# A change to a kernel

A Trainium2 kernel in raw Bass. Each change is traced through the code before it is run; then its result is given, and at the end why.

## The inputs

From the reference program:

~~~python
kernel_name = 'mk_lm_tower_d2_tok_ids768_r4_847d4d'
~~~

The reference program's inputs, by name, type and shape:

~~~text
x: int32 [64, 128]
itok_BS_0_255: int32 [64, 128]
mask_BS_i1_0: int32 [64, 128]
itok_BS_0_511: int32 [64, 128]
L0_tok_word_table: float32 [7500, 192]
L0_tok_demo_table: float32 [64, 192]
L0_tok_posi_table: float32 [128, 192]
L0_tok_seg_table: float32 [2, 192]
L0_tok_ln_gamma: float32 [192]
L0_tok_ln_beta: float32 [192]
L0_attn_Wqkv_w: float32 [576, 192]
L0_attn_Wqkv_b: float32 [576]
L0_attn_Wproj_w: float32 [192, 192]
L0_attn_Wproj_b: float32 [192]
L0_ffn_gate_w: float32 [192, 4]
L0_ffn_gate_b: float32 [4]
L0_ffn_gate_center: float32 [4]
L0_ffn_w1: float32 [4, 192, 768]
L0_ffn_b1: float32 [4, 768]
L0_ffn_w2: float32 [4, 768, 192]
L0_ffn_b2: float32 [4, 192]
L1_attn_W_in: float32 [768, 192]
L1_attn_conv_w: float32 [384, 4]
L1_attn_conv_b: float32 [384]
L1_attn_W_xproj: float32 [44, 384]
L1_attn_W_dt: float32 [384, 12]
L1_attn_b_dt: float32 [384]
L1_attn_A_log: float32 [384, 16]
L1_attn_D_param: float32 [384]
L1_attn_W_out: float32 [192, 384]
L1_ffn_router_w: float32 [192, 8]
L1_ffn_router_b: float32 [8]
L1_ffn_w1: float32 [8, 192, 768]
L1_ffn_b1: float32 [8, 768]
L1_ffn_w2: float32 [8, 768, 192]
L1_ffn_b2: float32 [8, 192]
~~~

## The kernel

This version passes the check below. Parts that the changes do not touch are left out, as marked.

~~~python
from contextlib import ExitStack
import concourse.bass as bass
from concourse import mybir
ALU = mybir.AluOpType
ACT = mybir.ActivationFunctionType
AX = mybir.AxisListType.X
F32 = mybir.dt.float32
BF16 = mybir.dt.bfloat16
I32 = mybir.dt.int32
U32 = mybir.dt.uint32
P = 128
B = 64
C = 192
CR = C - P
G = 4
NG = B // G
TOK = G * P
HEADS, HD = 12, 16
RG = 4
HC = HEADS // RG
HID = 768
HK = HID // P
E0, E1 = 4, 8
BIG = 1.0e10
class Phase(ExitStack):
    def __init__(self, nc):
        super().__init__()
        self.nc, self.sems = nc, []
# ... lines 29 to 34 stand in the diff
            starts = [n for n in nums if n - 1 not in nums]
            ends = [n + 1 for n in nums if n + 1 not in nums]
            with self.nc.Block() as block:
                @block.gpsimd
                def _(pool):
                    for a, b in zip(starts, ends):
                        pool.sem_clear(range(a, b))
        return super().__exit__(*exc)
def stand_alone(eng, go):
    eng.sem_inc(go, 1)
class LayerNorm:
    def __init__(self, nc, ctx, name, eps, K):
        self.nc, self.eps, self.const, self.go = nc, eps, K.mhalf, K.go
        sb = lambda n, s: ctx.enter_context(nc.sbuf_tensor(f"{name}_{n}", s, F32))
        sem = lambda n: ctx.sem(f"{name}_{n}")
# ... lines 50 to 55 left out
    def stats(self, dve, g, src):
        for j in range(G):
            dve.bn_stats(self.bn[:, j, :], src(j)).then_inc(self.bn_done, 1)
        for j in range(G):
            dve.wait_ge(self.bn_done, g * G + j + 1)
            stand_alone(dve, self.go)
            dve.bn_aggr(self.mv[:, j, :], self.bn[:, j, :]).then_inc(self.mv_done, 1)
    def rstd(self, pool, g):
        pool.wait_ge(self.mv_done, g * G + G)
        stand_alone(pool, self.go)
        pool.tensor_scalar(self.ve[:, :], self.mv[:, :, 1], self.eps, None, ALU.add).then_inc(self.eps_done, 1)
        pool.wait_ge(self.eps_done, g + 1)
        pool.tensor_tensor(self.rs[:, :], self.ve[:, :], self.const[:, 0:G], ALU.pow).then_inc(self.rs_done, 1)
    def normalise(self, dve, g, src, dst, done):
        dve.wait_ge(self.rs_done, g + 1)
        for j in range(G):
            dve.tensor_scalar(dst(j), src(j), self.mv[:, j, 0:1], self.rs[:, j:j + 1],
                              ALU.subtract, ALU.mult).then_inc(done, 1)
def constants(nc, ctx, A):
    sb = lambda n, s, dt=F32: ctx.enter_context(nc.sbuf_tensor(n, s, dt))
    sem = lambda n: ctx.sem(n)
    K = type("Constants", (), {})()
    K.ident = sb("ident", [P, P])
    K.identb = sb("identb", [P, P], BF16)
# ... lines 80 to 85 stand in the diff
        def _(pool):
            pool.memset(K.ident[:, :], 0.0).then_inc(zeroed, 1)
            pool.memset(K.identb[:, :], 0.0).then_inc(zeroed, 1)
            pool.memset(K.mhalf[:, :], -0.5)
            pool.memset(K.ones[:, :], 1.0)
            pool.wait_ge(zeroed, 2)
            for t in (K.ident, K.identb):
                pool.affine_select(out=t[:, :], in_=t[:, :], compare_op=ALU.not_equal, fill=1.0, base=0,
                                   pattern=[[-1, P]], channel_multiplier=1)
    return K
def attention_phase(nc, A, H, bank, K, X):
    with Phase(nc) as ctx:
        sb = lambda n, s, dt=F32: ctx.enter_context(nc.sbuf_tensor(n, s, dt))
        sem = lambda n: ctx.sem(n)
# ... lines 100 to 110 left out
        idx = sb("idx", [P, G], I32)
# ... lines 112 to 119 left out
        zTa, zTb = sb("zTa", [P, TOK]), sb("zTb", [CR + 1, TOK])
        V = [sb(f"V{i}", [P, G, HEADS, 32]) for i in range(2)]
        qT = [sb(f"qT{i}", [P, HC, TOK]) for i in range(2)]
        NE = 4
        mx = sb("mx", [P, NE, HC])
        S = sb("S", [P, NE, HC, P])
        ST = sb("ST", [P, NE, HC, P])
        OT = sb("OT", [P, 2, HC, P])
        ri = sb("ri", [P, 2, HEADS])
        at = sb("at", [P, 2, C])
        aTa, aTb = sb("aTa", [P, 2, P]), sb("aTb", [CR + 1, 2, P])
        ln_e = LayerNorm(nc, ctx, "ln_e", 1e-12, K)
        ln_a = LayerNorm(nc, ctx, "ln_a", 1e-5, K)
        CUTS = 12
# ... lines 134 to 140 stand in the diff
        s_qps, s_q = sem("qps_ready"), sem("q_ready")
        s_sc, s_mx, s_sub, s_exp = sem("scores_ready"), sem("max_ready"), sem("sub_ready"), sem("exp_ready")
        s_pT, s_pTc, s_pv = sem("probsT_ready"), sem("probsT_copied"), sem("pv_ready")
        s_OT, s_O, s_V = sem("heads_copied"), sem("heads_back"), sem("V_cleared")
        s_ri, s_at, s_aT, s_aTc = sem("rowsum_inv"), sem("att_ready"), sem("attT_ready"), sem("attT_copied")
        s_pr, s_out = sem("proj_ready"), sem("res_ready")
        OB = (5, 2)
# ... lines 148 to 152 left out
            def _(pool):
                pool.memset(wqp_a[:, :], 0.0).then_inc(cleared, 1)
                pool.memset(wqp_b[:, :], 0.0).then_inc(cleared, 1)
                pool.memset(mask[:, :, :], 0.0).then_inc(cleared, 1)
                pool.iota(col_i[:, :], pattern=[[0, 2]], base=0, channel_multiplier=1).then_inc(cleared, 1)
                pool.wait_ge(cleared, 4)
                pool.affine_select(out=mask[:, :, :], in_=mask[:, :, :], compare_op=ALU.is_ge,
                                   fill=-4.0 * BIG, base=0, pattern=[[0, HC], [-1, P]], channel_multiplier=1).then_inc(cleared, 1)
                pool.wait_ge(cleared, 5)
                pool.iota(col_i[64:128, 1:2], pattern=[[0, 1]], base=0, channel_multiplier=1).then_inc(cleared, 1)
                pool.wait_ge(cleared, 6)
                pool.tensor_copy(col[:, :], col_i[:, :])
            @block.vector
            def _(dve):
                for v in V:
                    dve.memset(v[:, :, :, :], 0.0).then_inc(s_V, 1)
                dve.wait_ge(s_V, 2)
                for v in V:
                    dve.memset(v[:, :, :, HD:HD + 1], 1.0)
                dve.memset(zeros[:, :], 0.0).then_inc(s_zeros, 1)
                dve.memset(mul3[:, :], 3.0).then_inc(mul3_set, 1)
                dve.memset(zTb[CR:CR + 1, :], 1.0)
                dve.memset(aTb[CR:CR + 1, :, :], 1.0)
                dve.wait_ge(mul3_set, 1)
                dve.memset(mul3[64:66, :], 1.0)
# ... lines 178 to 198 left out
        with nc.Block() as block:
# ... lines 200 to 214 left out
            first = lambda g: isinstance(g, int) and g == 0
            def ids_front(sp, g):
                if not isinstance(g, int) or g > 0:
                    sp.wait_ge(s_onehot, g * 2)
                sl = bass.ds(g * TOK, TOK)
# ... lines 220 to 223 left out
            def _(sp):
                ids_front(sp, 0)
                sp.wait_ge(s_zeros, 1)
                rows = X.rearrange("(q p r) c -> q p (r c)", q=CUTS, p=P)
                for q in range(CUTS):
                    sp.dma_start(rows[q, :, :], zeros[:, :]).then_inc(s_clr, 16)
                with sp.Fori(1, NG) as g:
                    ids_front(sp, g)
                sp.wait_ge(s_clr, 16 * CUTS)
# ... lines 233 to 252 left out
            def _(pool):
                pool_front(pool, 0)
                with pool.Fori(1, NG) as g:
                    pool_front(pool, g)
            def dve_front(dve, g):
                later = not isinstance(g, int) or g > 0
# ... lines 259 to 307 left out
            def dve_residual(dve, g, j):
# ... lines 309 to 312 left out
                hs = H[:, bass.ds(g * G + j, 1), :]
# ... lines 314 to 324 left out
            def _(dve):
                for step in dve_front(dve, 0).values():
                    step()
                every_group(dve, dve_body)
# ... lines 329 to 383 left out
            def _(act):
                act_keep(act, 0)
                act_zT(act, 0)
                for k in range(HC + 2):
                    act_q(act, 0, 0, k)
                every_group(act, act_body)
            def pe_embed(pe, g):
                later = not isinstance(g, int) or g > 0
# ... lines 392 to 394 left out
                for b in range(2):
                    for j in (2 * b, 2 * b + 1):
                        o = bank[:, 6 + b, (j % 2) * C:(j % 2 + 1) * C]
                        sl = slice(j * P, (j + 1) * P)
                        pe.matmul(o, oh_p[:, sl], posi_t[:, :], start=True, stop=False)
                        mm = pe.matmul(o, oh_d[:, sl], ds_t[:, :], start=False, stop=True)
                    mm.then_inc(s_embps, 1)
            def pe_zT(pe, g):
                pe.wait_ge(s_z, g * G + G)
                pe.wait_ge(s_emb, g * 2 + 2)
                for j in range(G):
                    mm = pe.transpose(bank[:, 6, j * P:(j + 1) * P], z[:, j, 0:P], K.ident[:, :])
                mm.then_inc(s_zTps, 1)
                for j in range(G):
                    mm = pe.transpose(bank[0:CR, 7, j * P:(j + 1) * P], z[:, j, P:C], K.ident[:, :])
                mm.then_inc(s_zTps, 1)
            def pe_q(pe, g, k):
# ... lines 412 to 419 left out
                else:
                    for j in (2 * (k - HC), 2 * (k - HC) + 1):
                        o = bank[:, 6 + k % 2, (j % 2) * C:(j % 2 + 1) * C]
                        sl = slice(j * P, (j + 1) * P)
                        pe.matmul(o, zTa[:, sl], wq_a[:, :], start=True, stop=False)
                        mm = pe.matmul(o, zTb[:, sl], wq_b[:, :], start=False, stop=True)
                    mm.then_inc(s_qps, 1)
            def pe_scores(pe, g, u, i):
# ... lines 428 to 434 left out
                for c in range(HC):
                    q = qT[i][32 * r:32 * r + HD, c, j * P:(j + 1) * P]
                    mm = pe.matmul(bank[:, u % 2, c * P:(c + 1) * P], q, q, start=False, stop=(c == HC - 1))
                mm.then_inc(s_sc, 1)
            def pe_probsT(pe, g, u):
# ... lines 440 to 443 left out
                for c in range(HC):
                    mm = pe.transpose(bank[:, 3 + u % 2, c * P:(c + 1) * P], S[:, u % NE, c, :], K.ident[:, :])
                mm.then_inc(s_pT, 1)
            def pe_pv(pe, g, u, i):
# ... lines 448 to 454 left out
                for c in range(HC):
                    h = RG * c + r
                    mm = pe.matmul(bank[32 * r:32 * r + 32, OB[j % 2], c * P:(c + 1) * P], V[i][:, j, h, :], ST[:, u % NE, c, :],
# ... lines 458 to 460 left out
            def pe_O(pe, g, j):
                pe.wait_ge(s_OT, g * G + j + 1)
                for c in range(HC):
                    mm = pe.transpose(bank[:, OB[j % 2], c * P:(c + 1) * P], OT[:, j % 2, c, :], K.ident[:, :])
                mm.then_inc(s_O, 1)
            def pe_aT(pe, g, j):
                pe.wait_ge(s_at, g * G + j + 1)
                pe.transpose(bank[:, OB[j % 2], 0:P], at[:, j % 2, 0:P], K.ident[:, :])
                pe.transpose(bank[0:CR, OB[j % 2], P:2 * P], at[:, j % 2, P:C], K.ident[:, :]).then_inc(s_aT, 1)
# ... lines 470 to 493 left out
            def _(pe):
                pe_embed(pe, 0)
                pe_zT(pe, 0)
# ... lines 497 to 509 stand in the diff
            sb2 = lambda n, s, dt=F32: c2.enter_context(nc.sbuf_tensor(f"{name}_{n}", s, dt))
            Z = sb2("Z", [P, B, C])
# ... lines 512 to 531 stand in the diff
                for dst, src in ((gw_a[:, :], A[name + "_gate"][0:P, :]), (gw_b[0:CR, :], A[name + "_gate"][P:C, :]),
                                 (gw_b[CR:CR + 1, :], A[name + "_gate_b"])):
# ... lines 534 to 599 stand in the diff
        sem = lambda n: ctx.sem(f"{name}q_{n}")
        tri = sb("tri", [P, P])
        irow = sb("irow", [P, 64], I32)
        row = sb("row", [P, 64])
        prio, lim, cen = sb("prio", [P, E]), sb("lim", [P, NJ]), sb("cen", [P, E])
        keep = sb("keep", [P, E, B])
        m = sb("m", [P, 2, B])
        pm = sb("pm", [P, B])
        oh = sb("oh", [P, 2, E, B])
# ... lines 609 to 618 left out
        s_dif, s_exp, s_all, s_rank, s_step = sem("margin_ready"), sem("exp_ready"), sem("choice_ready"), sem("ranks_ready"), sem("dve_step")
        def over_e(x):
            return x.rearrange("p e t -> p t e")
        with nc.Block() as block:
            @block.gpsimd
            def _(pool):
                pool.memset(tri[:, :], 1.0).then_inc(s_tri, 1)
                pool.iota(irow[:, :], pattern=[[1, 64]], base=0, channel_multiplier=0).then_inc(s_tri, 1)
                pool.wait_ge(s_tri, 2)
                pool.affine_select(out=tri[:, :], in_=tri[:, :], compare_op=ALU.is_gt, fill=0.0, base=0,
                                   pattern=[[1, P]], channel_multiplier=-1).then_inc(s_row, 1)
                pool.tensor_copy(row[:, :], irow[:, :]).then_inc(s_row, 1)
            if center:
                @block.sync
                def _(sp):
                    sp.dma_start(cen[:, :], A[center].partition_broadcast(P)).then_inc(s_cen, 16)
            @block.scalar
            def _(act):
                if top == 2:
                    act.wait_ge(s_dif, 1)
                    act.activation(ew[:, :], posf[:, :], ACT.Exp).then_inc(s_exp, 1)
            @block.tensor
            def _(pe):
                pe.wait_ge(s_all, 1)
                pe.wait_ge(s_row, 2)
                a = Aall[:, :, :].rearrange("p e t -> p (e t)")
                pe.matmul(bank[:, 0, 0:E * B], tri[:, :], a, start=True, stop=True)
                pe.matmul(bank[:, 1, 0:E * B], K.ones[:, :], a, start=True, stop=True).then_inc(s_rank, 1)
            @block.vector
            def _(dve):
# ... lines 649 to 694 left out
                step(dve.tensor_tensor_scan(tincl[:, :], one[:, :], tiles[:, :], 0.0, ALU.mult, ALU.add))
                step(dve.tensor_tensor(tbase[:, :], tincl[:, :], tiles[:, :], ALU.subtract))
                step(dve.scalar_tensor_tensor(pos[:, :, :], tbase[:, :].unsqueeze(2).to_broadcast([P, E, B]), float(TOK),
                                              pos[:, :, :], ALU.mult, ALU.add))
                for k in range(top):
                    step(dve.tensor_tensor(tmp[:, :, :], oh[:, k, :, :], pos[:, :, :], ALU.mult))
                    step(dve.reduce_sum(posf[:, :], over_e(tmp[:, :, :]), AX))
                    step(dve.tensor_copy(pos_i[:, k, :], posf[:, :]))
                step(dve.tensor_tensor(exc[:, :, :], row[0:1, 0:NT].unsqueeze(2).to_broadcast([1, NT, E]),
# ... lines 704 to 717 stand in the diff
            if not isinstance(i, int) or i > 0:
                pool.wait_ge(s_sc[b], i * n_dma)
            pool.tensor_copy(idx[b][:, :, :], pos_i[:, :, bass.ds(g * G, G)]).then_inc(s_idx, 1)
            pool.wait_ge(s_idx, g + 1)
            pool.wait_ge(s_st, g + 1)
            pool.sem_inc(s_alone, 1)
            for j in range(G):
                for k in range(top):
                    pool.indirect_dma_start(X, bass.IndirectOffsetOnAxis(idx[b][:, k, j:j + 1].bitcast(U32), 0),
                                            st[b][:, j, :], None).then_inc(s_sc[b], 16)
        s_alone = sem("stand_alone")
        with nc.Block() as block:
            @block.scalar
            def _(act):
                def pair(i):
                    for b in range(2):
                        if not isinstance(i, int) or i > 0:
                            act.wait_ge(s_sc[b], i * n_dma)
                            act.sem_inc(s_alone, 1)
                        act.copy(st[b][:, :, :], Z[:, bass.ds(i * (2 * G) + b * G, G), :]).then_inc(s_st, 1)
                pair(0)
                with act.Fori(1, NG // 2) as i:
                    pair(i)
            @block.gpsimd
            def _(pool):
                for b in range(2):
                    scatter(pool, 0, b)
                with pool.Fori(1, NG // 2) as i:
                    for b in range(2):
                        scatter(pool, i, b)
                for b in range(2):
                    pool.wait_ge(s_sc[b], NG // 2 * n_dma)
def expert_tiles(nc, name, A, bank, K, NT, ex_i, X, Y):
    with Phase(nc) as ctx:
        sb = lambda n, s, dt=F32: ctx.enter_context(nc.sbuf_tensor(f"{name}t_{n}", s, dt))
        sem = lambda n: ctx.sem(f"{name}t_{n}")
        two = range(2)
        w1a, w1b = [sb(f"w1a{b}", [P, HID]) for b in two], [sb(f"w1b{b}", [CR + 1, HID]) for b in two]
        w2, b2 = [sb(f"w2{b}", [P, HK, C]) for b in two], [sb(f"b2{b}", [P, C]) for b in two]
        x = [sb(f"x{b}", [P, G, C]) for b in two]
# ... lines 758 to 764 stand in the diff
        Yv = Y.rearrange("(s p j) c -> p s (j c)", p=P, j=G)
        W1, B1, W2, B2 = (A[f"{name}_{n}"] for n in ("w1", "b1", "w2", "b2"))
        YB = (5, 6)
        def tiles(step):
            step(0, 0)
            step(0, 1)
            yield 1, NT // 2
            if NT % 2:
                step(NT // 2, 0)
# ... lines 774 to 778 left out
        with nc.Block() as block:
            @block.sync
            def _(sp):
                def load(i, b):
                    s = i * 2 + b
                    e = sp.value_load(ex_i[0:1, bass.ds(s, 1)], min_val=0, max_val=A[f"{name}_w1"].shape[0] - 1)
                    if not isinstance(i, int) or i > 0:
                        sp.wait_ge(s_xTps, s * 2 - 2)
                    sp.dma_start(x[b][:, :, :].rearrange("p j c -> p (j c)"),
                                 Xv[:, bass.ds(s, 1), :].rearrange("p s n -> p (s n)")).then_inc(s_x[b], 16)
                    if not isinstance(i, int) or i > 0:
                        sp.wait_ge(s_y, (s - 1) * G)
                    sp.dma_start(w1a[b][:, :], W1[bass.ds(e, 1), 0:P, :].rearrange("a k n -> k (a n)")).then_inc(s_w[b], 16)
                    sp.dma_start(w1b[b][0:CR, :], W1[bass.ds(e, 1), P:C, :].rearrange("a k n -> k (a n)")).then_inc(s_w[b], 16)
                    sp.dma_start(w1b[b][CR:CR + 1, :], B1[bass.ds(e, 1), :]).then_inc(s_w[b], 16)
                    sp.dma_start(w2[b][:, :, :], W2[bass.ds(e, 1), :, :].rearrange("a (m p) c -> p (a m) c", p=P)).then_inc(s_w[b], 16)
# ... lines 795 to 797 left out
            def _(pool):
                def store(i, b):
                    s = i * 2 + b
                    pool.wait_ge(s_y, s * G + G)
                    pool.dma_start(Yv[:, bass.ds(s, 1), :].rearrange("p s n -> p (s n)"),
                                   y[b][:, :, :].rearrange("p j c -> p (j c)")).then_inc(s_yout[b], 16)
                run(pool, store)
                for b in two:
                    pool.wait_ge(s_yout[b], 16 * ((NT + 1 - b) // 2))
# ... lines 807 to 842 left out
            def _(act):
                def gelus(i, b):
                    s = i * 2 + b
                    if not isinstance(i, int) or i > 0:
                        act.wait_ge(s_yps, s * G - G)
                    for m in range(HK):
                        act.wait_ge(s_h, s * HK + m + 1)
                        act.activation(h[b][:, m, :], bank[:, 2 + m % 3, :], ACT.Gelu).then_inc(s_gelu, 1)
                run(act, gelus)
            @block.tensor
            def _(pe):
                def transposes(i, b):
                    s = i * 2 + b
                    pe.wait_ge(s_x[b], i * 16 + 16)
                    if not (isinstance(i, int) and i == 0 and b == 0):
                        pe.wait_ge(s_xT, s * 2)
                    for j in range(G):
                        mm = pe.transpose(bank[:, 0, j * P:(j + 1) * P], x[b][:, j, 0:P], K.ident[:, :])
                    mm.then_inc(s_xTps, 1)
                    for j in range(G):
                        mm = pe.transpose(bank[0:CR, 1, j * P:(j + 1) * P], x[b][:, j, P:C], K.ident[:, :])
                    mm.then_inc(s_xTps, 1)
                def first(i, b):
# ... lines 866 to 875 left out
                def second(i, b):
                    s = i * 2 + b
                    pe.wait_ge(s_gelu, s * HK + HK)
                    for j in range(G):
                        if j >= 2 or not (isinstance(i, int) and i == 0 and b == 0):
                            pe.wait_ge(s_y, s * G + j - 1)
                        for m in range(HK):
                            mm = pe.matmul(bank[:, YB[j % 2], 0:C], h[b][:, m, j * P:(j + 1) * P], w2[b][:, m, :],
                                           start=(m == 0), stop=(m == HK - 1))
                        mm.then_inc(s_yps, 1)
# ... lines 886 to 890 left out
                with pe.Fori(1, NT // 2) as i:
# ... lines 892 to 894 left out
                    first(i, 0)
                    transposes(i, 1)
                    second(i, 0)
                first(NT // 2 - 1, 1)
                if NT % 2:
                    transposes(NT // 2, 0)
                second(NT // 2 - 1, 1)
# ... lines 902 to 918 stand in the diff
                    g = i * 2 + b
                    if not isinstance(i, int) or i > 0:
                        pool.wait_ge(s_add, (g - 1) * adds)
                    pool.tensor_copy(idx[b][:, :, :], pos_i[:, :, bass.ds(g * G, G)]).then_inc(s_idx, 1)
                    pool.wait_ge(s_idx, g + 1)
                    pool.sem_inc(s_alone, 1)
                    for j in range(G):
                        for k in range(top):
                            pool.indirect_dma_start(yg[b][:, j, k, :], None, Y,
                                                    bass.IndirectOffsetOnAxis(idx[b][:, k, j:j + 1].bitcast(U32), 0)).then_inc(s_g[b], 16)
# ... lines 929 to 934 left out
            def _(dve):
                def add(i, b):
                    g = i * 2 + b
                    dve.wait_ge(s_g[b], i * n_dma + n_dma)
                    if top == 1:
                        hs = H[:, bass.ds(g * G, G), :]
                        dve.tensor_tensor(hs, hs, yg[b][:, :, 0, :], ALU.add).then_inc(s_add, 1)
                        return
                    for k in range(top):
                        for j in range(G):
                            hs = H[:, bass.ds(g * G + j, 1), :].rearrange("p a c -> p (a c)")
                            if k:
                                dve.wait_ge(s_add, g * adds + j + 1)
                            dve.scalar_tensor_tensor(hs, yg[b][:, j, k, :], wgt[:, k, bass.ds(g * G + j, 1)], hs,
                                                     ALU.mult, ALU.add).then_inc(s_add, 1)
                for b in range(2):
                    add(0, b)
# ... lines 952 to 958 stand in the diff
        two = range(2)
        DC, NS, TAPS, R = 3, 16, 4, 12
        BC = 2 * NS
        MID, LO, HI, DT = 0, BC, 2 * BC, 3 * BC
# ... lines 963 to 965 left out
        win_a, win_b = sb("win_a", [P, 2 * DC * P]), sb("win_b", [CR, 2 * DC * P])
        cw, cb = sb("cw", [P, DC, TAPS]), sb("cb", [P, DC])
        wx, wdt = sb("wx", [P, DC, DT + R]), sb("wdt", [DT + R, DC * P])
        bdt, Ac, Dp = sb("bdt", [P, DC]), sb("Ac", [P, DC, NS]), sb("Dp", [P, DC])
        wo = sb("wo", [P, DC, C])
        zTa, zTb = sb("zTa", [P, TOK]), sb("zTb", [CR, TOK])
        xp = sb("xp", [P, DC, G, PW])
# ... lines 973 to 978 stand in the diff
        parts = [sb(f"parts{d}", [DT, TOK], BF16) for d in two]
        r = sb("r", [P, DC, TOK])
        dt = [sb(f"dt{d}", [P, DC, TOK]) for d in two]
        u = [sb(f"u{d}", [P, DC, TOK]) for d in two]
        e, w1 = dt, u
        gz = sb("gz", [P, DC, TOK])
        ys = sb("ys", [P, DC, TOK])
        Bs = [sb(f"Bs{b}", [P, TOK]) for b in two]
        dA = [sb(f"dA{b}", [P, FL + 1]) for b in two]
        dBx = [sb(f"dBx{b}", [P, FL + 1]) for b in two]
        h = [sb(f"h{b}", [P, FL + 1]) for b in two]
        NPR = 4
        pr = [sb(f"pr{b}", [P, DC, TOK]) for b in range(NPR)]
        ln = LayerNorm(nc, ctx, "m_ln", 1e-5, K)
        loaded, cleared, s_Ac = sem("loaded"), sem("cleared"), sem("A_ready")
        s_z, s_zTps, s_zT = sem("z_ready"), sem("zTps_ready"), sem("zT_ready")
        s_xps, s_xp, s_zps, s_zc, s_gz = sem("xps_ready"), sem("xp_ready"), sem("zps_ready"), sem("z_copied"), sem("gate_ready")
        s_cvps, s_cv, s_xc, s_pjps, s_part = (sem(n) for n in ("convps_ready", "conv_ready", "xc_ready", "pjps_ready", "part_steps"))
        s_pdt, s_rem, s_lo = sem("pdt_ready"), sem("rem_ready"), sem("lo_ready")
# ... lines 998 to 1003 stand in the diff
        def data(t):
            return t[:, 0:FL].rearrange("p (c b t) -> p c b t", c=DC, b=G)[:, :, :, 1:L1]
        def seqs(t):
            return t[:, :, :].rearrange("p c (b t) -> p c b t", b=G)
        with nc.Block() as block:
            @block.sync
            def _(sp):
# ... lines 1011 to 1020 left out
                ):
                    sp.dma_start(dst, src).then_inc(loaded, 16)
            @block.scalar
            def _(act):
                act.wait_ge(loaded, 16 * 13)
                act.activation(Ac[:, :, :], Ac[:, :, :], ACT.Exp).then_inc(s_Ac, 1)
            @block.vector
            def _(dve):
                for b in two:
                    dve.memset(dA[b][:, :], 0.0)
                    dve.memset(dBx[b][:, :], 0.0)
                dve.memset(xp[:, :, :, :], 0.0)
                dve.wait_ge(loaded, 16 * 13)
                for c in range(DC):
                    for k in range(TAPS):
                        dve.tensor_scalar(dg[:, c, k, :], K.ident[:, :], cw[:, c, k:k + 1], None, ALU.mult)
                dve.wait_ge(s_Ac, 1)
                dve.tensor_scalar(Ac[:, :, :], Ac[:, :, :], -1.0, None, ALU.mult)
            @block.gpsimd
            def _(pool):
                pool.memset(E3[:, :], 0.0).then_inc(s_dg, 1)
                for i, o in enumerate((MID, LO, HI)):
                    pool.wait_ge(s_dg, i + 1)
                    pool.affine_select(out=E3[o:o + BC, :], in_=E3[o:o + BC, :], compare_op=ALU.not_equal, fill=1.0,
                                       base=0, pattern=[[-1, BC]], channel_multiplier=1).then_inc(s_dg, 1)
        def chain(g, d, norm=True, first=False):
            q = g * 2 + d
            static = isinstance(g, int)
            gl = g + d
            hh = lambda j: H[:, bass.ds(gl * G + j, 1), :].rearrange("p a c -> p (a c)")
            def pe_conv(pe, c):
# ... lines 1052 to 1059 left out
                for k in range(TAPS):
                    o = k if d == 0 else 2 * (TAPS - 1) - k
                    mm = pe.matmul(bank[:, 7 - c % 2, :], dg[:, c, k, :], xp[:, c, :, o:o + P], start=(k == 0), stop=(k == TAPS - 1))
# ... lines 1063 to 1075 left out
            def pe_proj(pe):
                pe.wait_ge(s_xc, q + 1)
                for c in range(DC):
                    mm = pe.matmul(bank[0:DT + R, 6, :], wx[:, c, :], xc[d][:, c, :], start=(c == 0), stop=(c == DC - 1))
# ... lines 1080 to 1115 left out
            def act_e(act):
# ... lines 1117 to 1122 left out
                act.activation(w1[d][:, :, :], e[d][:, :, :], ACT.Identity, bias=K.ones[:, 0:1]).then_inc(s_w1, 1)
# ... lines 1124 to 1127 left out
            def pool_er(pool):
                pool.wait_ge(s_e, q + 1)
                pool.tensor_tensor(r[:, :, :], r[:, :, :], e[d][:, :, :], ALU.add).then_inc(s_er, 1)
            def dve_dt(dve):
                dve.wait_ge(s_ln, q + 1)
                dve.scalar_tensor_tensor(w1[d][:, :, :], w1[d][:, :, :], -1.0, dt[d][:, :, :], ALU.add, ALU.subtract).then_inc(s_nc, 1)
                dve.wait_ge(s_nc, q + 1)
                dve.wait_ge(s_er, q + 1)
                dve.tensor_tensor(dt[d][:, :, :], r[:, :, :], w1[d][:, :, :], ALU.subtract).then_inc(s_sp, 1)
# ... lines 1137 to 1145 stand in the diff
                if not first:
                    pe.wait_ge(s_abs, (q + 1) * 2 * DC)
                for j in range(G):
                    mm = pe.transpose(bank[:, 6, j * P:(j + 1) * P], z[:, j, 0:P], K.ident[:, :])
                mm.then_inc(s_zTps, 1)
                for j in range(G):
                    mm = pe.transpose(bank[0:CR, 7, j * P:(j + 1) * P], z[:, j, P:C], K.ident[:, :])
                mm.then_inc(s_zTps, 1)
            def act_zT(act):
                if not first:
                    act.wait_ge(s_zps, gl * DC)
                act.wait_ge(s_zTps, gl * 2 + 1)
                act.copy(zTa[:, :], bank[:, 6, :]).then_inc(s_zT, 1)
                act.wait_ge(s_zTps, gl * 2 + 2)
                act.copy(zTb[:, :], bank[0:CR, 7, :]).then_inc(s_zT, 1)
            def pe_in(pe, c):
                s_ps, s_used = (s_xps, s_xp) if d == 0 else (s_zps, s_zc)
                if c == 0:
                    pe.wait_ge(s_zT, g * 2 + 2)
# ... lines 1165 to 1171 left out
                pe.matmul(o, win_b[:, m], zTb[:, :], start=False, stop=True).then_inc(s_ps, 1)
            def act_in(act, c):
                v = bank[:, 6 + c % 2, :]
                if d == 0:
# ... lines 1176 to 1178 left out
                    act.copy(xp[:, c, :, TAPS - 1:TAPS - 1 + P], v.rearrange("p (b t) -> p b t", b=G)).then_inc(s_xp, 1)
                else:
# ... lines 1181 to 1183 left out
                    act.copy(gz[:, c, :], v).then_inc(s_zc, 1)
            def pool_xs(pool):
                pool.wait_ge(s_xc, q + 1)
                if not static or g > 0:
                    pool.wait_ge(s_ops, g * 2)
                pool.tensor_tensor(ys[:, :, :], xc[0][:, :, :], xc[1][:, :, :], ALU.add).then_inc(s_xs, 1)
            W = {"pe": [], "act": [], "dve": [], "pool": []}
            def put(eng, unit, f, *a):
# ... lines 1192 to 1198 stand in the diff
            if d == 0:
                put("act", 0, act_zT)
            put("pe", 0, pe_in, 0); put("pe", 0, pe_in, 1)
            put("act", 2, act_in, 0); put("act", 2, act_in, 1)
            put("pe", 2, pe_in, 2); put("pe", 3, pe_conv, 0)
            put("act", 4, act_in, 2); put("act", 5, act_conv, 0)
            put("pe", 4, pe_conv, 1); put("pe", 5, pe_conv, 2)
            put("act", 6, act_conv, 1); put("act", 7, act_conv, 2); put("act", 7, act_xc)
# ... lines 1207 to 1249 left out
        def pe_sum(pe, g, d, n):
# ... lines 1251 to 1254 left out
            for c in range(DC):
                mm = pe.matmul(bank[:, c, :], K.ident[:, :], pr[n % NPR][:, c, :], start=(d == 0 and n == 0),
# ... lines 1257 to 1308 left out
        def pe_out(pe, g):
            pe.wait_ge(s_gy, g + 1)
            for j in range(G):
                for c in range(DC):
                    mm = pe.matmul(bank[:, j // 2, (j % 2) * C:(j % 2 + 1) * C], ys[:, c, j * P:(j + 1) * P],
# ... lines 1314 to 1316 left out
        def dve_out(dve, g):
            for b in two:
                dve.wait_ge(s_ops, g * 2 + b + 1)
                hs = H[:, bass.ds(g * G + 2 * b, 2), :]
# ... lines 1321 to 1375 left out
            def _(act):
                def main(act, g, d, n, end, prepare):
                    act_decay(act, g, d, n)
                    if not (end and n >= NS - 1):
                        act_B(act, *ahead(g, d, n, 1))
                    prepare()
                program(act, "act", main, lambda act: act_B(act, 0, 0, 0), nothing)
            @block.gpsimd
            def _(pool):
                def main(pool, g, d, n, end, prepare):
                    if n not in BY_DVE:
                        make_dBx(pool, g, d, n, s_dBx)
                    prepare()
                program(pool, "pool", main, nothing, nothing)
# ... lines 1390 to 1409 left out
def tower(nc, A, out, upto=4):
    with Phase(nc) as ctx:
        H = ctx.enter_context(nc.sbuf_tensor("H", [P, B, C], F32))
        bank = ctx.enter_context(nc.psum_tensor("bank", [P, 8, 512], F32))
        K = constants(nc, ctx, A)
        slots = (2 * B * P // TOK + E1 - 1) * TOK
        X = nc.dram_tensor("slots_x", (slots, C), F32).ap()
# ... lines 1417 to 1427 stand in the diff
            def _(sp):
                sp.dma_start(out.rearrange("(t p) c -> p t c", p=P), H[:, :, :]).then_inc(stored, 16)
                sp.wait_ge(stored, 16)
def layout(inputs):
# ... lines 1432 to 1457 left out
    A = {n: nc.dram_tensor(n, a.shape, mybir.dt.from_np(a.dtype), kind="ExternalInput").ap() for n, a in arrays.items()}
# ... lines 1459 to 1462 left out
~~~

## The check

Each version is built for the chip and then run in the instruction-level simulator with its race detector on. The run must end, and the outputs must be finite and agree with the reference within bounds. A version can fail by a data race, a semaphore race, a deadlock, NaN or inf, wrong values, a read of memory that it has not written, or a refusal by the build. The simulator fills memory that was never written with NaN and refuses most reads of bytes that still belong to an earlier tile.

## Change 1, to the kernel above

~~~diff
--- before.py
+++ after.py
@@ -29,6 +29,8 @@
     def sem(self, name):
         self.sems.append(self.enter_context(self.nc.semaphore(name)))
         return self.sems[-1]
+    def software(self, K, n):
+        return [K.software.pop() for _ in range(n)]
     def __exit__(self, *exc):
         if exc[0] is None and self.sems:
             nums = sorted(s.num for s in self.sems)
@@ -80,6 +82,7 @@
     K.mhalf = sb("mhalf", [P, G])
     K.ones = sb("ones", [P, P])
     K.go = sem("stand_alone")
+    K.software = [sem(f"software_dma{b}") for b in range(12)]
     zeroed, made = sem("const_zeroed"), sem("const_made")
     with nc.Block() as block:
         @block.gpsimd
@@ -134,7 +137,7 @@
         zeros = sb("zeros", [P, X.shape[0] // (P * CUTS) * C])
         s_zeros, s_clr = sem("zeros_set"), sem("slots_cleared")
         loaded, cleared, mul3_set = sem("a_loaded"), sem("a_cleared"), sem("mul3_set")
-        s_ids, s_idx, s_word = sem("ids_in"), sem("idx_ready"), sem("word_in")
+        s_ids, s_idx, s_word = sem("ids_in"), sem("idx_ready"), *ctx.software(K, 1)
         s_onehot, s_embps, s_emb = sem("onehot_ready"), sem("embps_ready"), sem("emb_ready")
         s_xn, s_gam, s_h1, s_h1kept = sem("xn_ready"), sem("gamma_done"), sem("h1_ready"), sem("h1_kept")
         s_z, s_zTps, s_zT = sem("z_ready"), sem("zTps_ready"), sem("zT_ready")
@@ -497,13 +500,17 @@
                 for k in range(HC + 2):
                     pe_q(pe, 0, k)
                 every_group(pe, pe_body)
-def expert_phase(nc, name, A, H, bank, K, E, top, center, X, Y):
-    NT = top * B * P // TOK + E - 1
+def expert_tiles_of(E, top):
+    return top * B * P // TOK + E - 1
+def expert_phase(nc, name, A, H, bank, K, E, top, center, X, Y, pos_i=None, out=None):
+    NT = expert_tiles_of(E, top)
     NJ = B * P // TOK
     with Phase(nc) as ctx:
         sb = lambda n, s, dt=F32: ctx.enter_context(nc.sbuf_tensor(f"{name}_{n}", s, dt))
         sem = lambda n: ctx.sem(f"{name}_{n}")
-        pos_i = sb("pos_i", [P, top, B], I32)
+        fetch = pos_i is None
+        if fetch:
+            pos_i = sb("pos_i", [P, top, B], I32)
         wgt = sb("wgt", [P, top, B])
         ex_i = sb("ex_i", [1, NT], I32)
         with Phase(nc) as c2:
@@ -512,20 +519,31 @@
             L = sb2("L", [P, E, B])
             router_pass(nc, name, A, H, bank, K, E, Z, L)
             routing(nc, name, A, bank, K, E, top, center, NT, NJ, L, pos_i, wgt, ex_i)
-            scatter_rows(nc, name, top, Z, pos_i, X)
+            scatter_rows(nc, name, K, top, Z, pos_i, X)
         X, Y = X[0:NT * TOK, :], Y[0:NT * TOK, :]
         expert_tiles(nc, name, A, bank, K, NT, ex_i, X, Y)
-        combine(nc, name, H, top, pos_i, wgt, Y)
+        if fetch:
+            combine(nc, name, K, H, top, pos_i, wgt, Y, out)
 def router_pass(nc, name, A, H, bank, K, E, Z, L):
     with Phase(nc) as ctx:
         sb = lambda n, s, dt=F32: ctx.enter_context(nc.sbuf_tensor(f"{name}r_{n}", s, dt))
         sem = lambda n: ctx.sem(f"{name}r_{n}")
+        two = range(2)
         gw_a, gw_b = sb("gw_a", [P, E]), sb("gw_b", [CR + 1, E])
-        z = sb("z", [P, G, C])
-        zTa, zTb = sb("zTa", [P, TOK]), sb("zTb", [CR + 1, TOK])
-        ln = LayerNorm(nc, ctx, name + "_ln", 1e-5, K)
+        z = [sb(f"z{b}", [P, G, C]) for b in two]
+        zTa, zTb = [sb(f"zTa{b}", [P, TOK]) for b in two], [sb(f"zTb{b}", [CR + 1, TOK]) for b in two]
+        lgT = [sb(f"lgT{b}", [E, TOK]) for b in two]
+        ln = [LayerNorm(nc, ctx, f"{name}_ln{b}", 1e-5, K) for b in two]
         loaded, ones = sem("loaded"), sem("ones")
         s_z, s_kept, s_zTps, s_zT, s_lg, s_L = (sem(n) for n in ("z_ready", "z_kept", "zTps_ready", "zT_ready", "logits_ready", "logits_kept"))
+        s_lT = sem("logitsT_ready")
+        s_lTc = sem("logitsT_copied")
+        PAIRS = NG // 2
+        def pairs(eng, body):
+            body(0, True, False)
+            with eng.Fori(1, PAIRS - 1) as i:
+                body(i, False, False)
+            body(PAIRS - 1, False, True)
         with nc.Block() as block:
             @block.sync
             def _(sp):
@@ -534,66 +552,102 @@
                     sp.dma_start(dst, src).then_inc(loaded, 16)
             @block.gpsimd
             def _(pool):
-                ln.rstd(pool, 0)
-                with pool.Fori(1, NG) as g:
-                    ln.rstd(pool, g)
-            def dve_step(dve, g):
-                later = not isinstance(g, int) or g > 0
-                h = lambda j: H[:, bass.ds(g * G + j, 1), :].rearrange("p a c -> p (a c)")
-                ln.stats(dve, g, h)
-                if later:
-                    dve.wait_ge(s_zTps, g * 2)
-                    dve.wait_ge(s_kept, g)
-                ln.normalise(dve, g, h, lambda j: z[:, j, :], s_z)
+                def body(i, first, last):
+                    for b in two:
+                        ln[b].rstd(pool, i)
+                pairs(pool, body)
             @block.vector
             def _(dve):
-                dve.memset(zTb[CR:CR + 1, :], 1.0).then_inc(ones, 1)
-                dve_step(dve, 0)
-                with dve.Fori(1, NG) as g:
-                    dve_step(dve, g)
-            def act_step(act, g):
-                act.wait_ge(s_z, g * G + G)
-                act.copy(Z[:, bass.ds(g * G, G), :], z[:, :, :]).then_inc(s_kept, 1)
-                if not isinstance(g, int) or g > 0:
-                    act.wait_ge(s_lg, g)
-                act.wait_ge(s_zTps, g * 2 + 1)
-                act.copy(zTa[:, :], bank[:, 0, :]).then_inc(s_zT, 1)
-                act.wait_ge(s_zTps, g * 2 + 2)
-                act.copy(zTb[0:CR, :], bank[0:CR, 1, :]).then_inc(s_zT, 1)
-                act.wait_ge(s_lg, g + 1)
-                act.copy(L[:, :, bass.ds(g * G, G)], bank[:, 2, 0:G * E].rearrange("p (j e) -> p e j", j=G)).then_inc(s_L, 1)
+                def rows(i, b):
+                    return lambda j: H[:, bass.ds((i * 2 + b) * G + j, 1), :].rearrange("p a c -> p (a c)")
+                def norm(i, b, first):
+                    g = i * 2 + b
+                    if not first:
+                        dve.wait_ge(s_zTps, (g - 1) * 2)
+                        dve.wait_ge(s_kept, g - 1)
+                    ln[b].normalise(dve, i, rows(i, b), lambda j: z[b][:, j, :], s_z)
+                def body(i, first, last):
+                    ln[1].stats(dve, i, rows(i, 1))
+                    norm(i, 0, first)
+                    if not last:
+                        ln[0].stats(dve, i + 1, rows(i + 1, 0))
+                    norm(i, 1, first)
+                for b in two:
+                    dve.memset(zTb[b][CR:CR + 1, :], 1.0).then_inc(ones, 1)
+                ln[0].stats(dve, 0, rows(0, 0))
+                pairs(dve, body)
             @block.scalar
             def _(act):
-                act_step(act, 0)
-                with act.Fori(1, NG) as g:
-                    act_step(act, g)
-            def pe_step(pe, g):
-                later = not isinstance(g, int) or g > 0
-                pe.wait_ge(s_z, g * G + G)
-                if later:
-                    pe.wait_ge(s_zT, g * 2)
-                for j in range(G):
-                    mm = pe.transpose(bank[:, 0, j * P:(j + 1) * P], z[:, j, 0:P], K.ident[:, :])
-                mm.then_inc(s_zTps, 1)
-                for j in range(G):
-                    mm = pe.transpose(bank[0:CR, 1, j * P:(j + 1) * P], z[:, j, P:C], K.ident[:, :])
-                mm.then_inc(s_zTps, 1)
-                pe.wait_ge(s_zT, g * 2 + 2)
-                if later:
-                    pe.wait_ge(s_L, g)
-                for j in range(G):
-                    sl = slice(j * P, (j + 1) * P)
-                    o = bank[:, 2, j * E:(j + 1) * E]
-                    pe.matmul(o, zTa[:, sl], gw_a[:, :], start=True, stop=False)
-                    mm = pe.matmul(o, zTb[:, sl], gw_b[:, :], start=False, stop=True)
-                mm.then_inc(s_lg, 1)
+                def zT(i, b, first):
+                    g = i * 2 + b
+                    act.wait_ge(s_z, g * G + G)
+                    act.copy(Z[:, bass.ds(g * G, G), :], z[b][:, :, :]).then_inc(s_kept, 1)
+                    if not first:
+                        act.wait_ge(s_lT, g - 1)
+                    act.wait_ge(s_zTps, g * 2 + 1)
+                    act.copy(zTa[b][:, :], bank[:, 3 * b, :]).then_inc(s_zT, 1)
+                    act.wait_ge(s_zTps, g * 2 + 2)
+                    act.copy(zTb[b][0:CR, :], bank[0:CR, 3 * b + 1, :]).then_inc(s_zT, 1)
+                def lT(i, b):
+                    act.wait_ge(s_lT, i * 2 + b + 1)
+                    act.copy(lgT[b][:, :], bank[0:E, 3 * b + 2, :]).then_inc(s_lTc, 1)
+                def keep(i, b):
+                    g = i * 2 + b
+                    act.wait_ge(s_lg, g + 1)
+                    act.copy(L[:, :, bass.ds(g * G, G)], bank[:, 3 * b + 2, 0:G * E].rearrange("p (j e) -> p e j", j=G)).then_inc(s_L, 1)
+                def body(i, first, last):
+                    zT(i, 0, first)
+                    if not first:
+                        lT(i - 1, 1)
+                        keep(i - 1, 0)
+                    zT(i, 1, first)
+                    lT(i, 0)
+                    if not first:
+                        keep(i - 1, 1)
+                pairs(act, body)
+                lT(PAIRS - 1, 1)
+                for b in two:
+                    keep(PAIRS - 1, b)
             @block.tensor
             def _(pe):
+                def transposes(i, b, first):
+                    g = i * 2 + b
+                    pe.wait_ge(s_z, g * G + G)
+                    if not first:
+                        pe.wait_ge(s_zT, (g - 1) * 2)
+                    for j in range(G):
+                        mm = pe.transpose(bank[:, 3 * b, j * P:(j + 1) * P], z[b][:, j, 0:P], K.ident[:, :])
+                    mm.then_inc(s_zTps, 1)
+                    for j in range(G):
+                        mm = pe.transpose(bank[0:CR, 3 * b + 1, j * P:(j + 1) * P], z[b][:, j, P:C], K.ident[:, :])
+                    mm.then_inc(s_zTps, 1)
+                def logits(i, b, first):
+                    g = i * 2 + b
+                    pe.wait_ge(s_zT, g * 2 + 2)
+                    if not first:
+                        pe.wait_ge(s_L, g - 1)
+                    pe.matmul(bank[0:E, 3 * b + 2, :], gw_a[:, :], zTa[b][:, :], start=True, stop=False)
+                    pe.matmul(bank[0:E, 3 * b + 2, :], gw_b[:, :], zTb[b][:, :], start=False, stop=True).then_inc(s_lT, 1)
+                def back(i, b):
+                    pe.wait_ge(s_lTc, i * 2 + b + 1)
+                    stand_alone(pe, K.go)
+                    for j in range(G):
+                        mm = pe.transpose(bank[:, 3 * b + 2, j * E:(j + 1) * E], lgT[b][:, j * P:(j + 1) * P], K.ident[0:E, 0:E])
+                    mm.then_inc(s_lg, 1)
+                def body(i, first, last):
+                    transposes(i, 1, first)
+                    if not first:
+                        back(i - 1, 1)
+                    logits(i, 0, first)
+                    if not last:
+                        transposes(i + 1, 0, False)
+                    back(i, 0)
+                    logits(i, 1, first)
                 pe.wait_ge(loaded, 48)
-                pe.wait_ge(ones, 1)
-                pe_step(pe, 0)
-                with pe.Fori(1, NG) as g:
-                    pe_step(pe, g)
+                pe.wait_ge(ones, 2)
+                transposes(0, 0, True)
+                pairs(pe, body)
+                back(PAIRS - 1, 1)
 def routing(nc, name, A, bank, K, E, top, center, NT, NJ, L, pos_i, wgt, ex_i):
     with Phase(nc) as ctx:
         sb = lambda n, s, dt=F32: ctx.enter_context(nc.sbuf_tensor(f"{name}q_{n}", s, dt))
@@ -704,14 +758,14 @@
                                        tincl[0:1, :].unsqueeze(1).to_broadcast([1, NT, E]), ALU.is_ge))
                 step(dve.reduce_sum(exf[:, :], exc[:, :, :], AX))
                 step(dve.tensor_scalar(ex_i[:, :], exf[:, :], float(E - 1), None, ALU.min))
-def scatter_rows(nc, name, top, Z, pos_i, X):
+def scatter_rows(nc, name, K, top, Z, pos_i, X):
     with Phase(nc) as ctx:
         sb = lambda n, s, dt=F32: ctx.enter_context(nc.sbuf_tensor(f"{name}s_{n}", s, dt))
         sem = lambda n: ctx.sem(f"{name}s_{n}")
         st = [sb(f"st{b}", [P, G, C]) for b in range(2)]
         idx = [sb(f"idx{b}", [P, top, G], I32) for b in range(2)]
         s_st, s_idx = sem("staged"), sem("idx_ready")
-        s_sc = [sem(f"scattered{b}") for b in range(2)]
+        s_sc = ctx.software(K, 2)
         n_dma = 16 * top * G
         def scatter(pool, i, b):
             g = i * 2 + b
@@ -758,7 +812,8 @@
         y = [sb(f"y{b}", [P, G, C]) for b in two]
         xTa, xTb = [sb(f"xTa{b}", [P, TOK]) for b in two], [sb(f"xTb{b}", [CR + 1, TOK]) for b in two]
         h = [sb(f"h{b}", [P, HK, TOK]) for b in two]
-        s_w, s_x, s_yout = ([sem(f"{n}{b}") for b in two] for n in ("w_in", "x_in", "y_stored"))
+        s_w, s_x = ([sem(f"{n}{b}") for b in two] for n in ("w_in", "x_in"))
+        s_yout = ctx.software(K, 2)
         s_ones, s_xTps, s_xT, s_h, s_gelu, s_yps, s_y = (
             sem(n) for n in ("ones", "xTps_ready", "xT_ready", "hidden_ready", "gelu_ready", "yps_ready", "y_ready"))
         Xv = X.rearrange("(s p j) c -> p s (j c)", p=P, j=G)
@@ -902,17 +957,26 @@
                 if NT % 2:
                     first(NT // 2, 0)
                     second(NT // 2, 0)
-def combine(nc, name, H, top, pos_i, wgt, Y):
+def combine(nc, name, K, H, top, pos_i, wgt, Y, out):
     with Phase(nc) as ctx:
         sb = lambda n, s, dt=F32: ctx.enter_context(nc.sbuf_tensor(f"{name}c_{n}", s, dt))
         sem = lambda n: ctx.sem(f"{name}c_{n}")
         yg = [sb(f"yg{b}", [P, G, top, C]) for b in range(2)]
         idx = [sb(f"idx{b}", [P, top, G], I32) for b in range(2)]
         s_idx, s_add, s_alone = sem("idx_ready"), sem("added"), sem("stand_alone")
-        s_g = [sem(f"gathered{b}") for b in range(2)]
+        s_g = ctx.software(K, 2)
         n_dma = 16 * top * G
         adds = 1 if top == 1 else top * G
+        stored = sem("stored")
+        rows = out.rearrange("(t p) c -> p t c", p=P)
         with nc.Block() as block:
+            @block.sync
+            def _(sp):
+                with sp.Fori(0, NG) as g:
+                    sp.wait_ge(s_add, g * adds + adds)
+                    part = bass.ds(g * G, G)
+                    sp.dma_start(rows[:, part, :], H[:, part, :]).then_inc(stored, 16)
+                sp.wait_ge(stored, 16 * NG)
             @block.gpsimd
             def _(pool):
                 def gather(i, b):
@@ -952,7 +1016,7 @@
                 with dve.Fori(1, NG // 2) as i:
                     for b in range(2):
                         add(i, b)
-def mamba_phase(nc, A, H, bank, K):
+def mamba_phase(nc, A, H, bank, K, pos_i, Y):
     with Phase(nc) as ctx:
         sb = lambda n, s, dt=F32: ctx.enter_context(nc.sbuf_tensor(f"m_{n}", s, dt))
         sem = lambda n: ctx.sem(f"m_{n}")
@@ -973,6 +1037,7 @@
         dg = sb("dg", [P, DC, TAPS, P])
         E3 = sb("E3", [DT, BC], BF16)
         z = sb("z", [P, G, C])
+        idx = sb("idx", [P, G], I32)
         xc = [sb(f"xc{d}", [P, DC, TOK]) for d in two]
         pdt = sb("pdt", [DT + R, TOK])
         rem = pdt[0:HI, :]
@@ -998,6 +1063,7 @@
         s_dtps, s_abs, s_e, s_w1, s_ln, s_nc, s_sp = (sem(n) for n in ("dtps_ready", "abs_ready", "e_ready", "e1_ready", "ln_ready", "corr_ready", "dt_ready"))
         s_er, s_dBv, s_dg = sem("r_plus_e_ready"), sem("dBx_by_dve"), sem("E3_steps")
         s_u, s_xs = sem("u_ready"), sem("xs_ready")
+        s_idx, s_got, s_added = sem("idx_ready"), *ctx.software(K, 1), sem("rows_added")
         s_Bps, s_B, s_Cps, s_dA, s_dBx, s_h, s_pr, s_red = (
             sem(n) for n in ("Bps_ready", "B_ready", "Cps_ready", "dA_ready", "dBx_ready", "h_ready", "readout_ready", "summed"))
         s_ys, s_gy, s_ops, s_out = sem("y_ready"), sem("gated_ready"), sem("outps_ready"), sem("res_ready")
@@ -1137,9 +1203,24 @@
             def dve_u(dve):
                 dve.wait_ge(s_sp, q + 1)
                 dve.tensor_tensor(u[d][:, :, :], dt[d][:, :, :], xc[d][:, :, :], ALU.mult).then_inc(s_u, 1)
+            def pool_rows(pool):
+                if not first:
+                    pool.wait_ge(s_zTps, gl * 2)
+                pool.tensor_copy(idx[:, :], pos_i[:, 0, bass.ds(gl * G, G)]).then_inc(s_idx, 1)
+                pool.wait_ge(s_idx, gl + 1)
+                stand_alone(pool, K.go)
+                for j in range(G):
+                    pool.indirect_dma_start(z[:, j, :], None, Y,
+                                            bass.IndirectOffsetOnAxis(idx[:, j:j + 1].bitcast(U32), 0)).then_inc(s_got, 16)
+            def dve_rows(dve):
+                hs = H[:, bass.ds(gl * G, G), :]
+                dve.wait_ge(s_got, (gl + 1) * 16 * G)
+                dve.tensor_tensor(hs, hs, z[:, :, :], ALU.add).then_inc(s_added, 1)
+            def dve_stats(dve):
+                dve.wait_ge(s_added, gl + 1)
+                stand_alone(dve, K.go)
+                ln.stats(dve, gl, hh)
             def dve_norm(dve):
-                if not first:
-                    dve.wait_ge(s_zTps, gl * 2)
                 ln.normalise(dve, gl, hh, lambda j: z[:, j, :], s_z)
             def pe_zT(pe):
                 pe.wait_ge(s_z, gl * G + G)
@@ -1192,7 +1273,9 @@
                 W[eng].append((unit, f, a))
             if norm and (d == 1 or first):
                 at = -8 if first else 8
-                put("dve", at, lambda dve: ln.stats(dve, gl, hh))
+                put("pool", -10 if first else 1, pool_rows)
+                put("dve", at - 1, dve_rows)
+                put("dve", at, dve_stats)
                 put("pool", at + 1, lambda pool: ln.rstd(pool, gl))
                 put("dve", at + 2, dve_norm)
                 put("pe", at + 6, pe_zT)
@@ -1417,11 +1500,13 @@
         Y = nc.dram_tensor("slots_y", (slots, C), F32).ap()
         attention_phase(nc, A, H, bank, K, X)
         if upto > 1:
-            expert_phase(nc, "f0", A, H, bank, K, E0, 1, "f0_center", X, Y)
-        if upto > 2:
-            mamba_phase(nc, A, H, bank, K)
+            with Phase(nc) as c2:
+                pos_i = c2.enter_context(nc.sbuf_tensor("f0_pos_i", [P, 1, B], I32))
+                expert_phase(nc, "f0", A, H, bank, K, E0, 1, "f0_center", X, Y, pos_i)
+                mamba_phase(nc, A, H, bank, K, pos_i, Y[0:expert_tiles_of(E0, 1) * TOK, :])
         if upto > 3:
-            expert_phase(nc, "f1", A, H, bank, K, E1, 2, None, X, Y)
+            expert_phase(nc, "f1", A, H, bank, K, E1, 2, None, X, Y, None, out)
+            return
         stored = ctx.sem("out_stored")
         with nc.Block() as block:
             @block.sync
~~~

### Trace

1. The hunks, in order.
- `Phase.software` pops entries of `K.software`. `constants` makes 12 semaphores in the tower's context.
- Attention: `s_word` comes from that list.
- `expert_tiles_of` is new, and `expert_phase` takes `pos_i` and `out`. `combine` runs only when `fetch` is set.
- `router_pass`: two-deep `z`, `zTa`, `zTb`, `lgT` and `ln`, banks 0-2 and 3-5, logits transposed and turned back, new `s_lT` and `s_lTc`.
- `scatter_rows`, `expert_tiles` and `combine` pop two semaphores each. `combine` also stores `out` from sync.
- Mamba: `idx`, `s_idx`, `s_got`, `s_added`, `pool_rows`, `dve_rows`, `dve_stats`. The `s_zTps` wait leaves `dve_norm`.
- Tower: `pos_i` spans f0 and mamba, and an early `return` follows f1.

2. Does the pool of 12 run out, or is an old count met? Pops: attention 1, f0 scatter 2, f0 tiles 2, f0 combine 0 (not called), mamba 1, f1 scatter 2, tiles 2, combine 2. The sum is 12. No entry is used twice, so each starts at 0, and the phases' `sem_clear` covers only `self.sems`, which does not hold them. The new `c2` phase has no semaphore, so its exit skips the clear. `return` inside the `with` leaves with `exc[0] is None`, and the tower's clear still runs after the last block.

3. Router order on PE: T(0,0); then per body T(i,1), back(i-1,1), logits(i,0), T(i+1,0), back(i,0), logits(i,1); at the end back(7,1). `s_zTps`, `s_lT` and `s_lg` therefore each rise in group order 0,1,2,… ACT: zT(i,0), lT(i-1,1), keep(i-1,0), zT(i,1), lT(i,0), keep(i-1,1); at the end lT(7,1), keep(7,0), keep(7,1). `s_lTc`, `s_zT`, `s_kept` and `s_L` also rise in group order.

4. Do these two orders lock? First trip: T0 needs `s_z` 4, T1 needs 8. logits0 needs `s_zT` 2, given by zT(0,0) after `s_zTps` 2. T2 needs `s_z` 12 and `s_zT` 2; DVE's norm(1,0) needs `s_zTps` 2 and `s_kept` 1, both there. back0 needs `s_lTc` 1: ACT passes zT(0,1), then lT(0,0) on `s_lT` 1. logits1 needs `s_zT` 4. Trip i=1: T3 needs `s_z` 16 and `s_zT` 4. back1 needs `s_lTc` 2, from lT(0,1) after zT(1,0), which needs `s_lT` 1 and `s_zTps` 6. logits2 needs `s_zT` 6 and `s_L` 1, and keep(0,0) needs `s_lg` 1 from back0. logits3 needs `s_L` 2, from keep(0,1) on `s_lg` 2 from back1. A middle trip repeats this with every index shifted. Last trip: T16 is skipped and `stats` for i+1 is skipped too; back15 needs `s_lTc` 16, and ACT's trailing lT(7,1) gives it. No cycle.

5. DVE and Pool: stats0(0), then stats1(i), norm0(i), stats0(i+1), norm1(i). Pool does rstd0(i), rstd1(i). norm0(i) waits for rs_done of `ln[0]`, whose statistics are already issued. Is `mv` of `ln[0]` overwritten by stats0(i+1) while Pool reads it? norm0(i) first waited for `rs_done` i+1, so Pool had finished. `rs` for i+1 is written only after `mv_done` from later DVE instructions, and the Trainium skill's TensorE page states that the VectorE queue is strict FIFO.

6. Buffer reuse in the router. `z[b]`: group g waits `s_zTps` (g-1)*2 and `s_kept` g-1, so group g-2 is fully read; g=2 gives 2 and 1. `zTa[b]`/`zTb[b]`: `s_lT` >= g-1 means logits of g-2 are complete. `lgT[b]`: lT(g) waits for logits(g), which waited `s_L` g-1, and keep(g-2) follows back(g-2). All closed. `zTb` row 64 is set by DVE for both buffers, and PE waits for `ones` 2.

7. PSUM banks. Banks 3b and 3b+1 are rewritten for g after `s_zT` (g-1)*2, that is, after both ACT reads of g-2. Bank 3b+2 goes logits, ACT read (`s_lTc`), back, ACT read (`s_L`), next logits. Does any other access fall into it meanwhile? The other group of the pair uses bank 5 against 2, so ACT and PE never meet in one bank. Logits use start=True over partitions 0:E and 512 columns, one 2 KiB bank, and the second matmul adds with its bits set. The four back transposes go to disjoint columns and accumulate nothing; clearing bits leaves data, by the Trainium skill's PSUM page.

8. Shapes: lhsT `gw_a` [128,E] with moving [128,512] gives [E,512]; `gw_b` [65,E] with `zTb` [65,512] matches. back: [E,128] with `K.ident[0:E, 0:E]` gives [128,E], all fp32. `keep` reads 0:G*E on 128 partitions, every column written. The sum is the same in K, so the logits keep their meaning.

9. Mamba rows. Who writes `pos_i` first? `routing` for f0, under the same handle, still allocated. Y's first 19*512 rows were stored and waited by Pool on `s_yout`. With top 1 the old add used no `wgt`, so the plain add is the same. For gl=0 Pool copies `idx`, waits `s_idx` 1, and issues four gathers, `s_got` 64. DVE waits 64, adds, `s_added` 1, then stats. For gl=5: Pool waits `s_zTps` 10, transposes of groups 0..4. Could the four DMAs' counts be met by another group's? The next group's gathers need the transposes, which need norm, which follows the wait for the full (gl+1)*64.

10. The removed wait in `dve_norm`: normalise writes `z` after DVE passed `s_got`, which follows Pool's `s_zTps` wait. `idx` rewritten for gl: the old gathers ended before `s_z` of gl-1 and so before those transposes. H rows of gl are touched by `dve_out` only for group g, and gl=g+1 is other rows. Deadlock: Pool slot 1 (or -10) needs only the earlier group's transposes, and DVE's slot 7 (or -9) comes after. How slots run, and whether -10 is walked, stands in lines left out; existing slot -8 shows negative slots in use.

11. Space in mamba: growth is 256+16 bytes. Named tensors, taking PW near 134 and FL as 12*129: H and constants 50448; weights win, cw, cb, wx, wdt, bdt, Ac, Dp, wo 11556; zT 4096; xp about 6432; dg 6144; E3 64; z 3072; xc 12288; pdt and parts 4096; r 6144; dt, u 24576; gz, ys 12288; Bs 4096; dA, dBx, h about 37176; pr 24576; LayerNorm about 160. That is 207212, with the growth 207484, against about 208 KiB. The definitions of PW and FL are left out, but about 5.5 KB remains.

12. `combine` store: adds=8, sync waits g*8+8 (8, 72 at g=8, 128 at g=15), after both k passes of group g. DVE later writes other groups only. `stored` is waited at 256 = 16*16, the total. All 64 row blocks are written, so the removed final store is not missed.

13. Nothing found fails. The riskiest new access is the gather into mamba's shared `z`, closed by `pool.wait_ge(s_zTps, gl * 2)` and the wait on `s_got`. What remains is the unseen slot runner and the space margin. The forecast is a pass.

Verdict before the run: it passes the check (chance of passing: 87 in 100).

### Result

The version passed the check.

## Why change 1 passed

A near version failed with a semaphore race:

~~~text
SemaphoreRace: Pool (I-4074) drains, which waits for semaphore $101 software_dma0 to reach 1536, the software DGE's count for the DMAs it queued on it, but the semaphore is at 512 after being decremented or cleared without a dma_reset: on hardware Pool is still waiting (dma_reset the semaphore before clearing it).
~~~

From that version to this one:

~~~diff
--- before.py
+++ after.py
@@ -31,6 +31,5 @@
         return self.sems[-1]
     def software(self, K, n):
-        self.sems += K.software[0:n]
-        return K.software[0:n]
+        return [K.software.pop() for _ in range(n)]
     def __exit__(self, *exc):
         if exc[0] is None and self.sems:
@@ -84,5 +83,5 @@
     K.ones = sb("ones", [P, P])
     K.go = sem("stand_alone")
-    K.software = [sem(f"software_dma{b}") for b in range(2)]
+    K.software = [sem(f"software_dma{b}") for b in range(12)]
     zeroed, made = sem("const_zeroed"), sem("const_made")
     with nc.Block() as block:
~~~

The easiest place to break was the life of the semaphores that Pool-issued DMAs increment. `return [K.software.pop() for _ in range(n)]` hands each one out once, and `range(12)` covers the requests exactly: 1 for attention, 2 + 2 for f0, 1 for mamba, 2 + 2 + 2 for f1. A popped semaphore never enters the inner phase's `self.sems`, so only the tower's exit clears it, after all these DMAs.

The near version returned `K.software[0:n]` from a pool of two and added them to `self.sems`, so the exit of each phase that took them ran `pool.sem_clear` on semaphores that a later phase used again. The message's numbers fit. The f0 scatter puts 8 groups × 64 = 512 on `software_dma0`. The difference, 1536 - 512 = 1024, equals 16 groups × 4 DMAs × 16, likely attention's `s_word` gathers, whose lines are left out.

The deciding rule comes from the message: the software DGE keeps counting the DMAs queued on a semaphore, and a clear without `dma_reset` does not lower that count, so if the semaphore is then used again for such DMAs, a later Pool drain that waits for them waits for a total that still includes the increments cleared away. The Trainium skill's DMA page says to dedicate one semaphore, at 0 on first DMA use. The pass is a simulator result; a chip run is not run.

The trace in hindsight. The forecast was right. Step 2 decided it: it counted twelve pops, found that "No entry is used twice", and saw that the phases' `sem_clear` does not hold them. It did not name the drain rule, by which a semaphore cleared without a `dma_reset` cannot serve such DMAs again. Step 10 leaves the slot runner to left-out lines, and step 11 assumes PW near 134 and FL as 12*129; its sum of 207484 bytes recounts correctly under those values. The result settles both doubts for this build: the kernel fits, and the schedule with `pool_rows` at -10 or 1 ends in the simulator.

To carry over. When a change pools or moves semaphores used by Pool-issued DMAs, check that none is cleared and then used again for such DMAs without a `dma_reset`, and count every request against the size of the pool.
